# A change to a kernel

A Trainium2 kernel in raw Bass. Each change is traced through the code before it is run; then its result is given, and at the end why.

## The inputs

From the reference program:

~~~python
kernel_name = 'mk_cond_seq_d4_seqx_r4_6dd6c8'
~~~

The reference program's inputs, by name, type and shape:

~~~text
x: float32 [8, 256, 288]
cond_1152: float32 [8, 288]
L0_cond_w_adaln: float32 [288, 1728]
L0_cond_b_adaln: float32 [1728]
L0_cond_w_qkv: float32 [288, 864]
L0_cond_b_qkv: float32 [864]
L0_cond_w_proj: float32 [288, 288]
L0_cond_b_proj: float32 [288]
L0_cond_w_gate: float32 [288, 4]
L0_cond_w1: float32 [4, 288, 1152]
L0_cond_b1: float32 [4, 1152]
L0_cond_w2: float32 [4, 1152, 288]
L0_cond_b2: float32 [4, 288]
L1_cond_qkv_w: float32 [288, 864]
L1_cond_qkv_b: float32 [864]
L1_cond_proj_w: float32 [288, 288]
L1_cond_proj_b: float32 [288]
L1_cond_fc1_w: float32 [288, 1152]
L1_cond_fc1_b: float32 [1152]
L1_cond_fc2_w: float32 [1152, 288]
L1_cond_fc2_b: float32 [288]
L1_cond_ada_w: float32 [288, 1728]
L1_cond_ada_b: float32 [1728]
L2_cond_W_qkv: float32 [288, 864]
L2_cond_b_qkv: float32 [864]
L2_cond_W_proj: float32 [288, 288]
L2_cond_b_proj: float32 [288]
L2_cond_W_fc1: float32 [288, 1152]
L2_cond_b_fc1: float32 [1152]
L2_cond_W_fc2: float32 [1152, 288]
L2_cond_b_fc2: float32 [288]
L2_cond_W_ada: float32 [288, 1728]
L2_cond_b_ada: float32 [1728]
L3_cond_P: float32 [288, 64]
L3_cond_W: float32 [2016, 288]
L3_cond_b: float32 [2016]
~~~

## The kernel

This version passes the check below. Parts that the changes do not touch are left out, as marked.

~~~python
from contextlib import ExitStack
import numpy as np
import concourse.bass as bass
from concourse import mybir
F32 = mybir.dt.float32
F16 = mybir.dt.float16
ALU = mybir.AluOpType
ACT = mybir.ActivationFunctionType
AX = mybir.AxisListType
B, T, C, NH, HD, HID, NE = 8, 256, 288, 16, 18, 1152, 4
NT = B * T // 128
WS = 64.0
QS = float(HD) ** -0.5
EPS = 1e-6
D = 64
NSQ = 12
# ... lines 17 to 23 stand in the diff
    if x is None:
        return
    if isinstance(x, list):
# ... lines 27 to 30 left out
class Step(dict):
    def __init__(self, kind, sem, first, value, fields):
        super().__init__(fields)
        self.kind, self.sem, self.first, self.value, self.end = kind, sem, first, value, 0.0
    def at(self, k):
        return (self.sem, self.first + k)
# ... lines 37 to 41 left out
class Ring:
    def __init__(self, items):
        self.items, self.free = items, [[] for _ in items]
    def take(self):
        i = min((i for i, f in enumerate(self.free) if f is not None), key=lambda i: ends(self.free[i]))
        last, self.free[i] = self.free[i], None
        return i, self.items[i], last
    def held(self):
        return all(f is None for f in self.free)
class Waits:
    def __init__(self, engine):
        self.engine, self.seen = engine, {}
    def wait_ge(self, *events):
        top = {}
        for x in flat(list(events)):
            sem, value = x if isinstance(x, tuple) else (x.sem, x.value)
            if self.seen.get(id(sem), 0) < value and (id(sem) not in top or top[id(sem)][1] < value):
                top[id(sem)] = (sem, value)
        for sem, value in top.values():
            self.seen[id(sem)] = value
            self.engine.wait_ge(sem, value)
# ... lines 63 to 68 left out
        free = sorted((f for f in ring.free if f is not None), key=ends)
# ... lines 70 to 76 left out
def slot(ring):
    return slots(ring, 1)
def two(ring):
    return slots(ring, 2)
def part(g, n):
    for _ in range(n):
# ... lines 83 to 87 left out
    for _ in g:
        pass
def program(nc, I, out, scr_ada, scr_v, scr_o, scr_w1, scr_w2):
    ctx = ExitStack()
    with ctx:
        def sb(name, shape, dt=F32):
            return ctx.enter_context(nc.sbuf_tensor(name, shape, dt))
# ... lines 95 to 100 left out
        pe, dve, act, pool, sp = (Lane(n) for n in ("pe", "dve", "act", "pool", "sp"))
        newest = [0.0]
        def do(lane, kind, cost, raises=None, incs=1, **fields):
            name = raises or kind
            s = sem(name)
            st = Step(kind, s, counts[name], counts[name] + incs, fields)
            counts[name] += incs
            lane.clock = max(lane.clock, max((ends(v) for v in fields.values() if isinstance(v, (Step, list))), default=0.0) + LAT) + cost
            st.end = lane.clock + (LANDS.get(kind, 2.2) if incs >= 16 else FILL if lane is pe else 0.0)
            newest[0] = max(newest[0], st.end)
            lane.steps.append(st)
            return st
        def sooner(before, *choices):
            at = ends(before)
            return min(choices, key=lambda x: max(x[0].clock, at) + x[1])
        def mm_cost(n, cols, wide=1):
# ... lines 117 to 123 left out
        XT = sb("XT", [128, 5, NT * 128], F16)
        W1 = sb("W1", [128, 5, HID], F16)
        W2 = sb("W2", [128, 19, C], F16)
        WQ = sb("WQ", [128, 5, 3 * C], F16)
# ... lines 128 to 136 stand in the diff
        QT = [sb(f"QT{i}", [128, 8, 256], F16) for i in range(2)]
        KT = [sb(f"KT{i}", [128, 8, 256], F16) for i in range(2)]
# ... lines 139 to 144 left out
        TM = [sb(f"TM{i}", [128, C]) for i in range(2)]
        ONES = sb("ONES", [128, 128], F16)
        CT = sb("CT", [96, 3, B])
        CS = sb("CS", [96, 3, 32])
        PLUS = sb("PLUS", [96, 2])
        OSM = sb("OSM", [96, 2 * C])
        OS = [OSM[:, i * C:(i + 1) * C] for i in range(2)]
        IDF = sb("IDF", [128, 128])
        IDH = sb("IDH", [128, 128], F16)
# ... lines 154 to 159 left out
        NM = sb("NM", [128, 2, 2, 8], F16)
# ... lines 161 to 178 left out
        UT = sb("UT", [128, C])
        WU = sb("WU", [128, 5, D], F16)
        OT = sb("OT", [128, 4, 256])
# ... lines 182 to 204 left out
        YL = [over([2, C]) for _ in range(2)]
# ... lines 206 to 208 left out
        QF, KF = ([z[u][:, :, :].rearrange("p a b -> p (a b)") for u in range(2)] for z in (QT, KT))
        VF = [V32[u][:, :, :, :].rearrange("p a b c -> p (a b) c") for u in range(2)]
        Z = [STG[i][0:D, 0:256] for i in range(3)]
        MB = [STG[i][0:D, 256:256 + C] for i in range(3)]
        OUT = [STG[i][:, 544:544 + 2 * C].rearrange("p (a c) -> p a c", c=C) for i in range(3)]
        STG += [H[:, :, :, :].rearrange("p a b c -> p (a b c)")[:, 2304 * i:2304 * i + 2304].bitcast(F32) for i in range(4)]
# ... lines 215 to 221 stand in the diff
        TR = [[] for _ in range(NT)]
        consts = do(pool, "consts", 8.0, incs=1)
        xt_ones = do(dve, "xt_ones", 2.5)
        dconsts = do(dve, "dconsts", 2.0, after=consts)
        c_in = do(sp, "c_in", 0.1, incs=16)
        x_in = [do(act, "x_in", 0.1, incs=16, raises=f"x_in{q}", q=q) for q in range(4)]
        for t in range(NT):
            XW[t] = [x_in[t // 4]]
# ... lines 230 to 236 stand in the diff
                some = range(min(wide, total - k))
                yield from slots(rSTG, len(some))
                held = [rSTG.take() for _ in some]
                bufs = tuple(i for i, _, _ in held)
                ld = [do(sp, "cond_in", 0.1, raises=f"stg{i}", incs=16 + 16 * len(some) * (g == 0), bufs=bufs, g=g,
                         w=w_v[:, :, (k + g) * C:(k + g + 1) * C], bias=tuple(bias[(k + x) * C:(k + x + 1) * C] for x in some), free=free) for g, (i, _, free) in enumerate(held)]
                yield
                yield from slot(rP)
                _, j, pf = rP.take()
                m = do(pe, "cond_mm", mm_cost(3, C, 4), bufs=bufs, j=j, src=ld, silu=silu, free=pf)
                yield [m]
                o, _, of = rOS.take()
                a = do(dve, "cond_add", 0.45, bufs=bufs, j=j, o=o, plus=plus(k, len(some)), mm=m, src=ld, free=of)
                rP.free[j] = [a]
# ... lines 251 to 259 stand in the diff
            cond_done.append(stores)
        def split_cols(dst, before, w, cols, scales, bias, eager=False):
# ... lines 262 to 267 left out
            for blk in range(3):
# ... lines 269 to 271 left out
                i, ld = loads[blk]
                fin = []
                for a, b, s in scales:
                    if blk < 2:
                        x = do(act, "w_hi", 0.2 + (b - a) * 0.00085, dst=dst, blk=blk, a=a, b=b, scale=s, i=i, src=ld, free=before)
                        y = do(dve, "w_lo", 0.1 + (b - a) * 0.0011, dst=dst, blk=blk, a=a, b=b, scale=s, i=i, src=ld, hi=x, free=before)
# ... lines 278 to 287 stand in the diff
                    fin.append(do(dve, "w_zero", 0.45, dst=dst, cols=cols, free=before))
                rSTG.free[i] = fin
# ... lines 290 to 359 left out
        def hold(kind):
# ... lines 361 to 364 left out
            turns["now"] = turns["last"] = kind
        def release():
            turns["now"] = None
# ... lines 368 to 389 stand in the diff
                t = 2 * b + n
# ... lines 391 to 415 stand in the diff
            tok["v", b] = [do(sp, "tv_in", 0.1, raises=f"tv_in{u}", incs=32, u=u, b=b, src=o, free=v32_rd[u])]
            made = dict(q=[], k=[])
# ... lines 418 to 434 left out
        def maxima_tokens(b):
# ... lines 436 to 438 left out
            def maxima(first):
                for c in range(first, 4, 2):
                    yield from two(rP)
                    _, j, pf = rP.take()
                    _, j2, pf2 = rP.take()
# ... lines 444 to 460 left out
            mt_rd[0] = [t2]
            tok["qk", 1, b] = [made["q"], made["k"], t2]
# ... lines 463 to 480 stand in the diff
                tok["ind"] = [do(dve, "ind_on", 0.3, free=[*qb_rd])]
            wr_q, wr_k, wr_v, full_q, full_k = [], [], [], [], []
# ... lines 483 to 535 left out
        def maxima_rows(L, b):
# ... lines 537 to 540 left out
            def maxima(first):
                for c in range(first, 8, 2):
                    yield from two(rP)
                    _, j, pf = rP.take()
                    _, j2, pf2 = rP.take()
# ... lines 546 to 562 left out
            mt_rd[0] = [t2]
            tok["qk", L, b] = [wr_q, wr_k, t2]
# ... lines 565 to 578 stand in the diff
                rE1.free[i] = [m]
                return m
            yield from hold("exp")
            for c in range(5):
                if c < 4:
                    yield from two(rP)
                    _, j, pf = rP.take()
                    _, j2, pf2 = rP.take()
# ... lines 587 to 619 left out
        def settle_tokens(b):
# ... lines 621 to 643 left out
            rE1.free[raw] = list(outs)
            tok["o", 1, b] = outs
# ... lines 646 to 659 stand in the diff
            def exps(c, s, js, m, ef):
                tables("exp")
# ... lines 662 to 666 left out
            def av(g, s, j, jf, ready):
# ... lines 668 to 736 left out
        def finish(L, b):
# ... lines 738 to 744 stand in the diff
            ms_ = []
            for n in range(2):
# ... lines 747 to 761 left out
                rTM.free[k] = [p]
                XW[t], XR[t] = [p], []
# ... lines 764 to 771 stand in the diff
                    yield from slot(rP)
# ... lines 773 to 781 left out
        def gates(c4):
            lg = [tok["lg", t] for t in range(4 * c4, 4 * c4 + 4)]
            top = do(dve, "g_top", 0.45, incs=2, c=c4, lg=lg, free=tok.get("cw"))
# ... lines 785 to 985 left out
        def rotated(first):
# ... lines 987 to 989 left out
            for b in range(first, B, 2):
# ... lines 991 to 1016 left out
                rSTG.free[i] = [m, do(sp, "out", 0.1, raises=f"out{i}", incs=16, i=i, b=b, src=ds)]
                yield
# ... lines 1019 to 1025 stand in the diff
        class Stream:
            def __init__(self):
# ... lines 1028 to 1137 left out
        def bank(st):
            return P[st["j"]]
        def half(st):
# ... lines 1141 to 1152 stand in the diff
        def _(e):
            q = Waits(e)
            def products(o, pairs_, st):
                for k, (l, r) in enumerate(pairs_):
                    ins = e.matmul(o, l, r, start=k == 0, stop=k == len(pairs_) - 1)
# ... lines 1158 to 1163 stand in the diff
                    for g, i in enumerate(st["bufs"]):
                        ins = e.matmul(bank(st)[32 * g:32 * g + 32, 0:C], CS[:, k, :], STG[i][0:96, k * C:(k + 1) * C], start=k == 0, stop=k == 2,
                                       tile_position=(0, 32 * g))
                ins.then_inc(st.sem)
            def xb_T(st):
                (j, j2), y = st["js"], st["y"]
                q.wait_ge(consts, st["full"], st["free"])
                for n in range(2):
# ... lines 1172 to 1174 left out
                    ins = e.transpose(P[j2][0:32, 128 * n:128 * n + 128], y[:, n, 256:C], IDF[:, :])
                ins.then_inc(st.sem)
            def qkv_mm(st):
                q.wait_ge(st["x"], st["w"], st["free"])
                products(bank(st)[:, 0:C], rows_by(st["t"], WQ, st["s"] * C, (st["s"] + 1) * C), st)
            def tqk_T(st):
# ... lines 1181 to 1331 left out
            def u_T(st):
                q.wait_ge(st["src"], st["free"])
                for k in range(3):
                    src = UT[0:D, k * 128:(k + 1) * 128] if k < 2 else NP[:, :, :].rearrange("p a b -> p (a b)")
                    ins = e.transpose(bank(st)[:, k * D:(k + 1) * D], src, IDF[0:D, 0:D])
                ins.then_inc(st.sem)
            def m_mm(st):
                b = st["b"]
                sl = slice(64 * (b % 2), 64 * (b % 2) + 64)
                q.wait_ge(st["e"], st["u"], st["free"])
                e.matmul(bank(st)[0:D, 0:C], st["cur"][sl, b // 2, 1, :], UT[sl, :], start=True, stop=True).then_inc(st.sem)
            def zr_mm(st):
                b = st["b"]
                q.wait_ge(st["x"], st["u"], st["free"])
                products(bank(st)[0:D, 0:256], [(WU[:, w, :], XT[:, x, b * 256:(b + 1) * 256]) for x, w in PRODUCTS], st)
            def r_mm(st):
# ... lines 1348 to 1354 stand in the diff
                work[st.kind](st)
        @block.vector
        def _(e):
            q = Waits(e)
            def d_consts(st):
                q.wait_ge(consts)
# ... lines 1361 to 1380 left out
            def ones_rows(st):
# ... lines 1382 to 1388 left out
            def cond_add(st):
                n, plus = 32 * len(st["bufs"]), st["plus"]
                Bb = STG[st["bufs"][0]][0:n, 3 * C:4 * C]
                q.wait_ge(st["mm"], st["src"], st["free"])
                e.scalar_tensor_tensor(out=OS[st["o"]][0:n, :], in0=bank(st)[0:n, 0:C], scalar=0.0 if plus is None else PLUS[0:n, plus:plus + 1], in1=Bb,
                                       op0=ALU.add, op1=ALU.add).then_inc(st.sem)
            def w_lo(st):
                a, b, blk, v = st["a"], st["b"], st["blk"], STG[st["i"]]
                q.wait_ge(st["hi"], st["src"], st["free"])
# ... lines 1398 to 1407 stand in the diff
            def w2_lo(st):
# ... lines 1409 to 1411 left out
                q.wait_ge(st["hi"], st["src"], st["free"])
                e.scalar_tensor_tensor(out=l, in0=S, scalar=WS, in1=h, op0=ALU.mult, op1=ALU.subtract).then_inc(st.sem)
            def w2_blo(st):
                Sb = STG[st["i"]][:, 3 * C:4 * C]
                q.wait_ge(st["hi"], st["src"])
                e.scalar_tensor_tensor(out=W2[32:64, 18, :], in0=Sb[32:64, :], scalar=WS, in1=W2[32:64, 18, :], op0=ALU.mult, op1=ALU.subtract).then_inc(st.sem)
            def x_lo(st):
# ... lines 1419 to 1427 stand in the diff
                e.bn_stats(STS[st["w"]][:, st["n"], :], X[:, st["t"], :]).then_inc(st.sem)
            def ln_aggr(st):
# ... lines 1430 to 1443 stand in the diff
                z = QB[st["n"]]
                q.wait_ge(st["hi"])
                e.scalar_tensor_tensor(out=z[:, :, 18:36], in0=heads_of(st), scalar=1.0 / WS, in1=z[:, :, 0:18], op0=ALU.mult, op1=ALU.subtract).then_inc(st.sem)
            def k_lo(st):
                z = KB[st["n"]]
                q.wait_ge(st["hi"])
# ... lines 1450 to 1499 left out
            def top(st):
# ... lines 1501 to 1511 left out
            def av_norm(st):
                n = st["n"]
                q.wait_ge(st["src"], st["rec"], st["free"])
                e.tensor_tensor(YO[:, n, :].rearrange("p (h d) -> p h d", d=HD), turned_heads(st)[:, :, 0:HD],
# ... lines 1516 to 1522 stand in the diff
            def gate_views(st):
                return [LG[:, 4 * st["c"]:4 * st["c"] + 4, :], CWA[:, 4 * st["c"]:4 * st["c"] + 4, :], CWM[:, :, :]]
# ... lines 1525 to 1603 left out
                q.wait_ge(st["src"], st["at"], (st.sem, st.first) if st.first else None)
# ... lines 1605 to 1653 left out
            def u_out(st):
                ps = bank(st)
# ... lines 1656 to 1661 left out
            def wu_lo(st):
                p3 = bank(st)[:, 0:3 * D].rearrange("p (k n) -> p k n", k=3)
                q.wait_ge(st["hi"])
                e.scalar_tensor_tensor(out=WU[:, 3:5, :], in0=p3[:, 0:2, :], scalar=WS, in1=WU[:, 0:2, :], op0=ALU.mult, op1=ALU.subtract).then_inc(st.sem)
                e.scalar_tensor_tensor(out=WU[64:128, 2, :], in0=p3[64:128, 2, :], scalar=WS, in1=WU[64:128, 2, :], op0=ALU.mult, op1=ALU.subtract).then_inc(st.sem)
                q.wait_ge(st.at(2))
                e.memset(WU[96:128, 2, :], 0.0).then_inc(st.sem)
# ... lines 1669 to 1676 stand in the diff
                        v_rows=v_rows, n_low=n_low, n_first=n_first, n_copy=n_copy, p_add=p_add, p_copy=p_copy, z_out=z_out, u_out=u_out, wu_lo=wu_lo, r_add=r_add)
            for st in dve.steps:
                work[st.kind](st)
        @block.scalar
        def _(e):
            q = Waits(e)
            def xin(st):
                k = 4 * st["q"]
                e.dma_start(X[:, k:k + 4, :], x_v[:, k:k + 4, :]).then_inc(st.sem, 16)
            def silu_(st):
                q.wait_ge(st["src"], st["zero"])
                e.activation(CS[:, :, 0:B], CT[:, :, :], ACT.Silu).then_inc(st.sem)
            def w_hi(st):
                a, b = st["a"], st["b"]
                q.wait_ge(st["src"], st["free"])
                e.activation(st["dst"][:, st["blk"], a:b], STG[st["i"]][:, a:b], ACT.Copy, scale=st["scale"]).then_inc(st.sem)
            def w_hi3(st):
                a, b, z = st["a"], st["b"], st["rows"]
                q.wait_ge(st["src"], st["free"])
                e.activation(st["dst"][0:z, 2, a:b], STG[st["i"]][0:z, a:b], ACT.Copy, scale=st["scale"]).then_inc(st.sem)
            def w_bias(st):
                a, b = st["a"], st["b"]
                q.wait_ge(st["lo"])
                e.activation(st["dst"][96:97, 2, a:b], STG[st["i"]][96:97, a:b], ACT.Copy, scale=st["scale"]).then_inc(st.sem)
            def w2_hi(st):
                c = st["c"]
                q.wait_ge(st["src"], st["free"])
                e.activation(W2[:, 6 * c:6 * c + 5:2, :], STG[st["i"]][:, 0:3 * C].rearrange("p (m n) -> p m n", m=3), ACT.Copy, scale=WS).then_inc(st.sem)
# ... lines 1705 to 1716 stand in the diff
                e.activation(YL[w][:, 0, :], X[:, 2 * b, :], ACT.Identity, scale=RSS[w][:, 1, 0:1], bias=RSS[w][:, 0, 0:1])
                e.activation(YL[w][:, 1, :], X[:, 2 * b + 1, :], ACT.Identity, scale=RSS[w][:, 1, 1:2], bias=RSS[w][:, 0, 1:2]).then_inc(st.sem)
            def tv(st):
                q.wait_ge(st["src"], st["free"])
                e.activation(V1[:, st["n"], :], bank(st)[:, 0:C], ACT.Copy, scale=1.0 / WS).then_inc(st.sem)
# ... lines 1722 to 1785 left out
            def wu_hi(st):
                q.wait_ge(st["src"])
                e.activation(WU[:, 0:3, :], bank(st)[:, 0:3 * D].rearrange("p (k n) -> p k n", k=3), ACT.Copy, scale=WS).then_inc(st.sem)
            def m_out(st):
                q.wait_ge(st["src"], st["free"])
                e.activation(MB[st["i"]], bank(st)[0:D, 0:C], ACT.Copy).then_inc(st.sem)
# ... lines 1792 to 1798 stand in the diff
                work[st.kind](st)
        @block.gpsimd
        def _(e):
            q = Waits(e)
            s_fill = sem("fill")
            def consts_(st):
# ... lines 1805 to 1821 left out
            def ln_eps(st):
# ... lines 1823 to 1825 left out
                e.tensor_scalar(RSS[w][:, 0, :], MVS[w][:, :, 1], EPS, None, ALU.add).then_inc(st.sem)
            def ln_pow(st):
                w = st["w"]
                q.wait_ge(consts, st["src"])
                e.tensor_tensor(RSS[w][:, 1, :], RSS[w][:, 0, :], PH[:, :], ALU.pow).then_inc(st.sem)
            def ln_mean(st):
# ... lines 1832 to 1841 stand in the diff
                e.tensor_tensor(X[:, t, :], X[:, t, :], TM[st["k"]][:, :], ALU.add).then_inc(st.sem)
            def h_lo(st):
                m = st["m"]
                q.wait_ge(st["src"], st["free"])
                e.tensor_tensor(H[:, m, 1, :], G32[st["gi"]][:, :], H[:, m, 0, :], ALU.subtract).then_inc(st.sem)
# ... lines 1847 to 1850 left out
            def hh_root(st):
                q.wait_ge(st["src"], st["half"])
# ... lines 1853 to 1859 stand in the diff
        @block.sync
        def _(e):
            q = Waits(e)
            def cin(st):
                e.dma_start(CT[:, :, :], I["cT"].rearrange("(k p) b -> p k b", p=96)).then_inc(st.sem, 16)
            def pin(st):
                e.dma_start(AT[:, :], I["PT"]).then_inc(st.sem, 16)
            def cond_in(st):
                g, bufs = st["g"], st["bufs"]
                q.wait_ge(st["free"])
                e.dma_start(STG[bufs[g]][0:96, 0:3 * C].rearrange("p (k n) -> p k n", k=3), st["w"]).then_inc(st.sem, 16)
                if g == 0:
                    for x, bias in enumerate(st["bias"]):
# ... lines 1873 to 1879 stand in the diff
                q.wait_ge(st["free"])
                if blk < 2:
                    e.dma_start(S[:, 0:cols], w[blk * 128:(blk + 1) * 128, :]).then_inc(st.sem, 16)
                else:
                    for g in range(3):
                        e.dma_start(S[32 * g:32 * g + 32, 0:cols], w[256:288, :]).then_inc(st.sem, 16)
                    if st["bias"] is not None:
                        e.dma_start(S[96:128, 0:cols], st["bias"].partition_broadcast(32)).then_inc(st.sem, 16)
            def w2_in(st):
                i = st["i"]
                q.wait_ge(st["free"])
                e.dma_start(STG[i][:, 0:3 * C].rearrange("p (m n) -> p m n", m=3), st["w"]).then_inc(st.sem, 16)
                if st["c"] == 0:
                    e.dma_start(STG[i][:, 3 * C:4 * C], st["bias"].partition_broadcast(128)).then_inc(st.sem, 16)
            def w_keep(st):
                q.wait_ge(st["full"])
                e.dma_start(st["dst"], st["src"][:, :, :]).then_inc(st.sem, 16)
# ... lines 1897 to 1908 stand in the diff
                e.dma_start(G2[:, :, :], scr_ada[st["L"], 2 * c:2 * c + 2, 5 * C:6 * C].partition_broadcast(128)).then_inc(st.sem, 16)
            def top_row(st):
# ... lines 1911 to 1914 left out
            def wp1_in(st):
# ... lines 1916 to 1919 left out
                e.dma_start(WP1[HD:HD + 1, 0, :], st["bias"].rearrange("(a n) -> a n", a=1)).then_inc(st.sem, 16)
            def tv_out(st):
                q.wait_ge(st["src"])
                e.dma_start(scr_o[st["b"]].rearrange("(n p) c -> p n c", n=2), V1[:, :, :]).then_inc(st.sem, 16)
            def tv_in(st):
# ... lines 1925 to 1928 left out
            def t_row(st):
# ... lines 1930 to 1933 left out
            def v_in(st):
# ... lines 1935 to 1939 left out
            def u_dup(st):
                q.wait_ge(st["src"])
                e.dma_start(UT[D:2 * D, :], UT[0:D, :]).then_inc(st.sem, 16)
            def out_(st):
# ... lines 1944 to 1951 stand in the diff
                e.wait_ge(sems[name], counts[name])
# ... lines 1953 to 1955 left out
def layouts(inp):
    def r(a, *s):
        return np.ascontiguousarray(a).reshape(*s)
    I = {"x": r(inp["x"], B * T, C), "cT": np.ascontiguousarray(np.asarray(inp["cond_1152"]).T)}
# ... lines 1960 to 1963 left out
        L, n = k[:2], k[8:]
# ... lines 1965 to 1978 left out
    scr_ada = nc.dram_tensor("scr_ada", (3, B, 6 * C), F32, kind="Internal").ap()
# ... lines 1980 to 1992 left out
~~~

## The check

Each version is built for the chip and then run in the instruction-level simulator with its race detector on. The run must end, and the outputs must be finite and agree with the reference within bounds. A version can fail by a data race, a semaphore race, a deadlock, NaN or inf, wrong values, a read of memory that it has not written, or a refusal by the build. The simulator fills memory that was never written with NaN and refuses most reads of bytes that still belong to an earlier tile. The race detector takes semaphore waits and drains, with what follows from them, as order. Queue order serves between TensorE's matmuls and transposes, except in the row-tile case below; on another engine it does not order a compute instruction's write after an earlier compute instruction's read, whatever the distance. It also counts as data races, when nothing orders them, two engines on one PSUM bank and 32-partition quadrant, reads included; two matmuls from different row tiles of one tiling mode into one bank and quadrant; and two Pool instructions in which different Q7 cores both read or both write the same 16 partitions, the cores being counted from each operand's start partition. A wait on an engine's compute instruction covers its earlier compute instructions. Most reads of SBUF or PSUM bytes last written under another tensor's name are refused, padding included.

## Change 1, to the kernel above

~~~diff
--- before.py
+++ after.py
@@ -17,7 +17,7 @@
 AR = 12800
 PRODUCTS = [(0, 0), (1, 1), (2, 2), (3, 0), (4, 1), (0, 3), (1, 4)]
 LAT, FILL, TAB = 0.08, 0.15, 1.3
-LANDS = dict(w_back=6.0, w_keep=5.8, ad_in=3.9, ae_in=4.3, g2_in=4.0, x_in=7.5, w_in=5.0, w2_in=6.0, cond_in=5.0, tv_in=3.3)
+LANDS = dict(w_back=6.0, w_keep=5.8, g1_in=3.3, g2_in=4.0, x_in=7.5, w_in=5.0, w2_in=6.0, cond_in=5.0, tv_in=3.3)
 AHEAD = 3
 SLACK, BIAS = -0.3, 0.2
 def flat(x):
@@ -128,9 +128,9 @@
         WP = sb("WP", [128, 5, C], F16)
         WG = sb("WG", [128, 5, NE], F16)
         STG = [sb(f"STG{i}", [128, 1152]) for i in range(3)]
-        ADB = sb("ADB", [128, 10 * C])
-        AD1 = [ADB[:, 2 * i * C:(2 * i + 2) * C] for i in range(2)]
-        AD2 = [ADB[:, (4 + 3 * i) * C:(7 + 3 * i) * C] for i in range(2)]
+        G1 = sb("G1", [128, 2, C])
+        SC = sb("SC", [128, 3, 6, 3, B])
+        FULL = [sb(f"FULL{i}", [128, 3, 256]) for i in range(2)]
         G2 = sb("G2", [128, 2, C])
         H = sb("H", [128, 9, 2, 512], F16)
         ARENA = sb("ARENA", [128, AR], F16)
@@ -215,7 +215,7 @@
         P = [ctx.enter_context(nc.psum_tensor(f"P{i}", [128, 512], F32))[:, :] for i in range(8)]
         rP = Ring(range(8))
         rYL = [Ring([0]), Ring([1])]
-        rE, rE1, rTM, rG, rOS, rSTG = Ring([0, 1]), Ring(range(4)), Ring([0, 1]), Ring([0, 1]), Ring([0, 1]), Ring(range(7))
+        rE, rE1, rTM, rF, rG, rOS, rSTG = Ring([0, 1]), Ring(range(4)), Ring([0, 1]), Ring([0, 1]), Ring([0, 1]), Ring([0, 1]), Ring(range(7))
         XW = [[] for _ in range(NT)]
         XR = [[] for _ in range(NT)]
         TW = [[] for _ in range(NT)]
@@ -230,7 +230,7 @@
         silu = do(act, "silu", 0.5, src=c_in, zero=xt_ones)
         tok = {}
         cond_done = []
-        def cond_rows(w, bias, n, dst, plus, name, wide):
+        def cond_rows(w, bias, n, dst, plus, name, wide, L=None):
             w_v = w.rearrange("(k p) n -> p k n", p=96)
             stores, total = [], n // C
             for k in range(0, total, wide):
@@ -251,9 +251,23 @@
                 for i in bufs:
                     rSTG.free[i] = [m, a]
                 yield [a]
-                s = do(sp, "cond_out", 0.1, raises=f"os{o}", incs=16 * len(some), o=o, dst=tuple(dst[:, (k + g) * C:(k + g + 1) * C] for g in some), src=a)
-                rOS.free[o] = [s]
-                stores = [x for x in stores if x.sem is not s.sem] + [s]
+                last = []
+                some = [g for g in some if L is None or k + g in (2, 5)]
+                if some:
+                    last.append(do(sp, "cond_out", 0.1, raises=f"os{o}", incs=16 * len(some), o=o, gs=tuple(some), dst=tuple(dst[:, (k + g) * C:(k + g + 1) * C] for g in some), src=a))
+                    stores = [x for x in stores if x.sem is not last[0].sem] + last
+                if L is not None:
+                    yield from slot(rP)
+                    _, j, pf = rP.take()
+                    m = do(pe, "cond_T", 0.4, o=o, n=32 * len(bufs), j=j, src=a, free=pf)
+                    rOS.free[o] = last + [m]
+                    yield [m]
+                    c = do(act, "cond_cols", 0.65, L=L, k=k, n=len(bufs), j=j, src=m)
+                    rP.free[j] = [c]
+                    for g in range(len(bufs)):
+                        tok["cols", L, k + g] = c
+                else:
+                    rOS.free[o] = last
                 for g in some:
                     tok[name, k + g] = list(stores)
                 yield
@@ -278,10 +292,9 @@
                         fin += [x, y]
                     else:
                         x = do(act, "w_hi3", 0.2 + (b - a) * 0.00085, dst=dst, rows=96 if bias is None else 128, a=a, b=b, scale=s, i=i, src=ld, free=before)
-                        y = do(dve, "w_lo3", 0.1 + (b - a) * 0.0011, dst=dst, p=64, a=a, b=b, scale=s, i=i, src=ld, hi=x)
+                        y = do(dve, "w_lo3", 0.1 + (b - a) * 0.0011, dst=dst, rows=32 if bias is None else 64, a=a, b=b, scale=s, i=i, src=ld, hi=x)
                         fin += [x, y]
                         if bias is not None:
-                            y = do(dve, "w_lo3", 0.1 + (b - a) * 0.0011, dst=dst, p=96, a=a, b=b, scale=s, i=i, src=ld, hi=x)
                             x = do(act, "w_bias", 0.2 + (b - a) * 0.00085, dst=dst, a=a, b=b, scale=s, i=i, src=ld, lo=y)
                             fin += [x, y]
                 if blk == 2 and bias is None:
@@ -368,22 +381,22 @@
         def copy(kind, c_act, c_dve, **fields):
             lane, c = sooner([v for v in fields.values() if isinstance(v, (Step, list))], (act, c_act), (dve, c_dve))
             return do(lane, kind, c, raises=f"{kind}_{lane.name}", **fields)
-        def to_columns(b, y, full, mixed=False):
+        def to_columns(b, y, full):
             yield from two(rP)
             _, j, pf = rP.take()
             _, j2, pf2 = rP.take()
-            m = do(pe, "xb_T", 0.7, y=y, js=(j, j2), full=full, free=[pf, pf2])
+            m = do(pe, "xb_T", 0.8, y=y, js=(j, j2), full=full, free=[pf, pf2])
             yield [m]
             before = TR[2 * b] + TR[2 * b + 1]
-            hi = do(act, "x_hi", 1.0, b=b, mixed=mixed, js=(j, j2), src=m, free=before)
+            hi = do(act, "x_hi", 1.0, b=b, js=(j, j2), src=m, free=before)
             yield [hi]
-            lo = do(dve, "x_lo", 1.3, b=b, mixed=mixed, js=(j, j2), src=m, hi=hi, free=before)
+            lo = do(dve, "x_lo", 1.35, b=b, js=(j, j2), src=m, hi=hi, free=before)
             rP.free[j], rP.free[j2] = [hi, lo], [hi, lo]
             for t in (2 * b, 2 * b + 1):
                 TW[t], TR[t] = [xt_ones, hi, lo], []
             tok["read"] = [m]
             yield
-        def layernorm(w, L, b, sc, sh, rows, mixed=False, ask=None):
+        def layernorm(w, L, b, sc, sh, mixed=False):
             i, _, free = rYL[w].take()
             aggr = []
             for n in range(2):
@@ -391,25 +404,37 @@
                 s = do(dve, "ln_stats", 0.45, w=w, n=n, t=t, x=XW[t], free=tok.get(("st", w)))
                 aggr.append(do(dve, "ln_aggr", 0.18, w=w, n=n, src=s, free=tok.get(("mv", w))))
             tok["st", w] = list(aggr)
-            p = do(pool, "ln_eps", 0.6, w=w, src=aggr, free=tok.get(("mv", w)))
+            p = do(pool, "ln_eps", 0.74, w=w, src=aggr, free=tok.get(("mv", w)))
             p = do(pool, "ln_pow", 0.8, w=w, src=p)
-            p = do(pool, "ln_mean", 0.4, raises="ln_pow", w=w, src=p)
+            p = do(pool, "ln_mean", 0.35, raises="ln_pow", w=w, src=p)
             yield
             z = do(act, "ln_z", 1.2, w=w, b=b, power=p, x=[XW[2 * b], XW[2 * b + 1]], free=free)
             for t in (2 * b, 2 * b + 1):
                 XR[t] = XR[t] + [z]
             tok["mv", w] = [z]
             yield
-            while (("ada", L), 1) not in tok:
+            yield from two(rP)
+            _, j, pf = rP.take()
+            _, j2, pf2 = rP.take()
+            m = do(pe, "xb_T", 0.8, y=YL[w], js=(j, j2), full=z, free=[pf, pf2])
+            rYL[w].free[0] = [m]
+            yield [m]
+            while ("cols", L, sc) not in tok or rF.held():
                 yield "wait"
-            s = do(dve, "ln_scale", 0.76, w=w, sc=sc, src=z, rows=rows or ask())
-            yield
-            lane, cost = sooner([s], (pool, 1.5), (dve, 0.76))
-            r = do(lane, "ln_shift", cost, raises=f"ln_shift_{lane.name}", w=w, sh=sh, src=s)
-            yield
-            yield from to_columns(b, YL[w], r, mixed)
-            rYL[w].free[0] = tok["read"]
-            tok["lnd"] = [r]
+            _, i, ff = rF.take()
+            cols = [tok["cols", L, sc], tok["cols", L, sh]]
+            before = TR[2 * b] + TR[2 * b + 1]
+            f = copy("full", 1.1 + BIAS, 1.15, L=L, b=b, sc=sc, sh=sh, mixed=mixed, i=i, js=(j, j2), src=m, cols=cols, free=ff)
+            rP.free[j], rP.free[j2] = [f], [f]
+            yield [f]
+            hi = copy("m_hi", 0.95 + BIAS, 0.75, b=b, i=i, src=f, free=before)
+            yield [hi]
+            lane, cost = sooner([hi], (pool, 2.3), (dve, 1.35))
+            lo = do(lane, "m_lo", cost, raises=f"m_lo_{lane.name}", b=b, i=i, src=hi, free=before)
+            rF.free[i] = [lo]
+            for t in (2 * b, 2 * b + 1):
+                TW[t], TR[t] = [xt_ones, hi, lo], []
+            yield
         def prep_tokens(b, u, wr_v, full_q, full_k):
             o = do(sp, "tv_out", 0.1, incs=16, b=b, src=wr_v)
             v1_rd[0] = [o]
@@ -463,18 +488,14 @@
             yield
         qt_rd, kt_rd, v32_rd = [[], []], [[], []], [[], []]
         qb_rd, kb_rd, nm_rd, mt_rd, v1_rd = [[], []], [[], []], [[]], [[]], [[]]
-        ad_rd, ae_rd = [[], []], [[], []]
+        g1_rd = [[], []]
         flags = set()
         def prep(L, b):
             if L:
                 yield from ms.wait(L - 1, b)
             u = b % 2
-            def ask():
-                return do(sp, "ad_in", 0.1, raises=f"ad{u}", incs=16, u=u, L=L, b=b, free=ad_rd[u], src=tok[("ada", L), 1])
-            rows = ask() if (("ada", L), 1) in tok else None
-            yield
-            yield from layernorm(0, L, b, AD1[u][:, C:2 * C], AD1[u][:, 0:C], rows, L == 1, ask)
-            ad_rd[u] = list(tok["lnd"])
+            yield
+            yield from layernorm(0, L, b, 1, 0, L == 1)
             if L == 2 and b == 0:
                 tok["ind"] = [do(dve, "ind_off", 0.15, free=[*qb_rd])]
             if L == 1 and b == 0:
@@ -565,14 +586,14 @@
             yield
         ot_rd, dn_rd, yo_rd = [[]], [[]], [[]]
         def attend_tokens(b):
-            while ("qk", 1, b) not in tok or ae_rd[b % 2] is None:
+            while ("qk", 1, b) not in tok or g1_rd[b % 2] is None or (("ada", 1), 2) not in tok:
                 yield "wait"
             u = b % 2
             if b == 0:
                 for i in range(4):
                     rE1.free[i] = list(rE.free[i // 2])
-            tok["ad", b] = do(sp, "ae_in", 0.1, raises=f"ae{u}", incs=16, u=u, L=1, b=b, free=ae_rd[u], src=tok[("ada", 1), 4])
-            ae_rd[u] = None
+            tok["g1", b] = do(sp, "g1_in", 0.1, raises=f"g1_{u}", incs=16, u=u, L=1, b=b, free=g1_rd[u], src=tok[("ada", 1), 2])
+            g1_rd[u] = None
             late, sums, raw = None, None, None
             def product(c, i, ready, j, jf, js, jsf):
                 m = do(pe, "t_av", 1.05, u=u, c=c, i=i, j=j, js=js, e=ready, free=[jf, jsf], v=tok["v", b])
@@ -646,14 +667,14 @@
             ot_rd[0] = None
             yield
         def attend(L, b):
-            while ("qk", L, b) not in tok or ae_rd[b % 2] is None:
+            while ("qk", L, b) not in tok or g1_rd[b % 2] is None or (("ada", L), 2) not in tok:
                 yield "wait"
             u = b % 2
             if L == 2 and b == 0:
                 for i in range(2):
                     rE.free[i] = [rE1.free[2 * i], rE1.free[2 * i + 1]]
-            tok["ad", b] = do(sp, "ae_in", 0.1, raises=f"ae{u}", incs=16, u=u, L=L, b=b, free=ae_rd[u], src=tok[("ada", L), 4])
-            ae_rd[u] = None
+            tok["g1", b] = do(sp, "g1_in", 0.1, raises=f"g1_{u}", incs=16, u=u, L=L, b=b, free=g1_rd[u], src=tok[("ada", L), 2])
+            g1_rd[u] = None
             turned = []
             def scores(c, s, js, before):
                 return do(pe, "s_mm", 0.33, u=u, c=c, js=js, qk=tok["qk", L, b], free=before)
@@ -738,7 +759,7 @@
             while ("o", L, b) not in tok:
                 yield "wait"
             u = b % 2
-            rows = tok["ad", b]
+            rows = tok["g1", b]
             if L != 1:
                 yield from to_columns(b, YO, tok["o", L, b])
                 yo_rd[0] = tok["read"]
@@ -764,8 +785,8 @@
                 yield "free" if n == 0 else None
             if L == 1:
                 ot_rd[0] = ms_
-            yield from layernorm(1, L, b, AD2[u][:, 2 * C:3 * C], AD2[u][:, C:2 * C], rows)
-            ae_rd[u] = [tok["lnd"], v]
+            g1_rd[u] = [v]
+            yield from layernorm(1, L, b, 4, 3)
             if L == 0:
                 for n in range(2):
                     t = 2 * b + n
@@ -1019,7 +1040,7 @@
         cond_done_v = [None]
         def ada(L):
             w, b = LW[L]["a"]
-            yield from cond_rows(I[w], I[b], 6 * C, scr_ada[L], lambda k, n: 1 if k in (0, 3) else 0 if k == 4 else None, ("ada", L), 3 if L == 0 else 2)
+            yield from cond_rows(I[w], I[b], 6 * C, scr_ada[L], lambda k, n: 1 if k in (0, 3) else 0 if k == 4 else None, ("ada", L), 2, L)
         def vrows():
             yield from cond_rows(I["L3_WT"], I["L3_bp"], 11 * C, scr_v, lambda k, n: None, "v_rows", 2)
             cond_done_v[0] = cond_done[-1]
@@ -1141,12 +1162,14 @@
             return P[st["j"]].bitcast(F16)
         def columns(st):
             b, (j, j2) = st["b"], st["js"]
-            sl = slice(256 * b, 256 * b + 256)
-            if not st["mixed"]:
-                return [(slice(0, 2), P[j].rearrange("p (k t) -> p k t", k=2))], P[j2][0:32, 0:256], sl
-            return [(k, P[j][:, 256 * k:256 * k + 256].rearrange("p (e g a) -> p g e a", e=2, a=4)) for k in range(2)], P[j2][0:32, 0:256].rearrange("p (e g a) -> p g e a", e=2, a=4), sl
-        def like(st, x):
-            return x.rearrange("p (g e a) -> p g e a", e=2, a=4) if st["mixed"] else x
+            return P[j].rearrange("p (k t) -> p k t", k=2), P[j2][0:32, 0:256], slice(256 * b, 256 * b + 256)
+        def modulated(st, dst):
+            b, (j, j2) = st["b"], st["js"]
+            for k, n in enumerate((128, 128, 32)):
+                o, x = dst(k, n), P[j][:, 256 * k:256 * k + 256] if k < 2 else P[j2][0:32, 0:256]
+                if st["mixed"]:
+                    o, x = o.rearrange("p (g e a) -> p g e a", e=2, a=4), x.rearrange("p (e g a) -> p g e a", e=2, a=4)
+                yield o, x, SC[0:n, st["L"], st["sc"], k, b:b + 1], SC[0:n, st["L"], st["sh"], k, b:b + 1]
         def quads(st):
             return P[st["j"]].rearrange("p (q k n) -> p q k n", q=4, k=2)
         @block.tensor
@@ -1158,6 +1181,12 @@
                 ins.then_inc(st.sem)
             def rows_by(t, w, a, b):
                 return [(XT[:, x, t * 128:(t + 1) * 128], w[:, y, a:b]) for x, y in PRODUCTS]
+            def cond_T(st):
+                n = st["n"]
+                q.wait_ge(consts, st["src"], st["free"])
+                for k, z in enumerate((128, 128, 32)):
+                    ins = e.transpose(bank(st)[0:z, 64 * k:64 * k + n], OS[st["o"]][0:n, 128 * k:128 * k + z], IDF[0:n, 0:n])
+                ins.then_inc(st.sem)
             def cond_mm(st):
                 q.wait_ge(st["src"], st["silu"], st["free"])
                 for k in range(3):
@@ -1348,7 +1377,7 @@
                 n = st["n"]
                 q.wait_ge(st["z"], st["m"], st["free"])
                 e.matmul(bank(st)[:, 0:C], Z[st["i"]][:, n * 128:(n + 1) * 128], MB[st["i"]], start=True, stop=True).then_inc(st.sem)
-            work = dict(cond_mm=cond_mm, xb_T=xb_T, qkv_mm=qkv_mm, tqk_T=tqk_T, t_top_mm=t_top_mm, t_top_T=t_top_T, t_s=t_s, t_av=t_av, t_bc=t_bc, t_proj=t_proj, qk_T=qk_T, top_mm=top_mm, top_T=top_T, s_mm=s_mm, av=av, o_T=o_T, proj_mm=proj_mm,
+            work = dict(cond_mm=cond_mm, cond_T=cond_T, xb_T=xb_T, qkv_mm=qkv_mm, tqk_T=tqk_T, t_top_mm=t_top_mm, t_top_T=t_top_T, t_s=t_s, t_av=t_av, t_bc=t_bc, t_proj=t_proj, qk_T=qk_T, top_mm=top_mm, top_T=top_T, s_mm=s_mm, av=av, o_T=o_T, proj_mm=proj_mm,
                         gate_mm=gate_mm, up_mm=up_mm, down_mm=down_mm, pairs=pairs, hh_mm=hh_mm, v_T=v_T, v_gram=v_gram, n_T=n_T, n_sq=n_sq,
                         p_mm=p_mm, p_T=p_T, z_mm=z_mm, u_mm=u_mm, u_T=u_T, m_mm=m_mm, zr_mm=zr_mm, r_mm=r_mm)
             for st in pe.steps:
@@ -1398,10 +1427,10 @@
                 e.scalar_tensor_tensor(out=st["dst"][:, 3 + blk, a:b], in0=v[:, a:b], scalar=st["scale"], in1=st["dst"][:, blk, a:b],
                                        op0=ALU.mult, op1=ALU.subtract).then_inc(st.sem)
             def w_lo3(st):
-                a, b, p, v = st["a"], st["b"], st["p"], STG[st["i"]]
-                l = st["dst"][p:p + 32, 2, a:b]
+                a, b, z = st["a"], st["b"], 64 + st["rows"]
+                l = st["dst"][64:z, 2, a:b]
                 q.wait_ge(st["hi"], st["src"])
-                e.scalar_tensor_tensor(out=l, in0=v[p:p + 32, a:b], scalar=st["scale"], in1=l, op0=ALU.mult, op1=ALU.subtract).then_inc(st.sem)
+                e.scalar_tensor_tensor(out=l, in0=STG[st["i"]][64:z, a:b], scalar=st["scale"], in1=l, op0=ALU.mult, op1=ALU.subtract).then_inc(st.sem)
             def w_zero(st):
                 q.wait_ge(st["free"])
                 e.memset(st["dst"][96:128, 2, 0:st["cols"]], 0.0).then_inc(st.sem)
@@ -1419,9 +1448,25 @@
                 main, tail, sl = columns(st)
                 high, low, same = (XT[32 * k:32 * k + 32, 2, sl] for k in range(3))
                 q.wait_ge(st["src"], st["hi"], st["free"])
-                for k, part_ in main:
-                    e.tensor_tensor(like(st, XT[:, 3:5, :][:, k, sl]), part_, like(st, XT[:, 0:2, :][:, k, sl]), ALU.subtract)
-                e.tensor_tensor(like(st, low), tail, like(st, high), ALU.subtract)
+                e.tensor_tensor(XT[:, 3:5, sl], main, XT[:, 0:2, sl], ALU.subtract)
+                e.tensor_tensor(low, tail, high, ALU.subtract)
+                e.tensor_copy(same, high).then_inc(st.sem)
+            def full(st):
+                q.wait_ge(st["src"], st["cols"], st["free"])
+                for o, x, sc, sh in modulated(st, lambda k, n: FULL[st["i"]][0:n, k, :]):
+                    ins = e.tensor_scalar(o, x, sc, sh, ALU.mult, ALU.add)
+                ins.then_inc(st.sem)
+            def m_hi(st):
+                sl = slice(256 * st["b"], 256 * st["b"] + 256)
+                q.wait_ge(st["src"], st["free"])
+                e.tensor_copy(XT[:, 0:2, sl], FULL[st["i"]][:, 0:2, :])
+                e.tensor_copy(XT[0:32, 2, sl], FULL[st["i"]][0:32, 2, :]).then_inc(st.sem)
+            def m_lo(st):
+                sl = slice(256 * st["b"], 256 * st["b"] + 256)
+                high, low, same = (XT[32 * k:32 * k + 32, 2, sl] for k in range(3))
+                q.wait_ge(st["src"], st["free"])
+                e.tensor_tensor(XT[:, 3:5, sl], FULL[st["i"]][:, 0:2, :], XT[:, 0:2, sl], ALU.subtract)
+                e.tensor_tensor(low, FULL[st["i"]][0:32, 2, :], high, ALU.subtract)
                 e.tensor_copy(same, high).then_inc(st.sem)
             def ln_stats(st):
                 q.wait_ge(st["x"], st["free"])
@@ -1430,14 +1475,6 @@
                 w, n = st["w"], st["n"]
                 q.wait_ge(st["src"], st["free"])
                 e.bn_aggr(MVS[w][:, n, :], STS[w][:, n, :]).then_inc(st.sem)
-            def ln_scale(st):
-                y = YL[st["w"]]
-                q.wait_ge(st["src"], st["rows"])
-                e.tensor_tensor(y, y, st["sc"].unsqueeze(1).broadcast_to([128, 2, C]), ALU.mult).then_inc(st.sem)
-            def ln_shift(st):
-                y = YL[st["w"]]
-                q.wait_ge(st["src"])
-                e.tensor_tensor(y, y, st["sh"].unsqueeze(1).broadcast_to([128, 2, C]), ALU.add).then_inc(st.sem)
             def heads_of(st):
                 return bank(st)[:, 0:C].rearrange("p (h d) -> p h d", d=HD)
             def q_lo(st):
@@ -1516,7 +1553,7 @@
                                 DN[:, n, :].unsqueeze(2).broadcast_to([128, NH, HD]), ALU.mult).then_inc(st.sem)
             def proj_gate(st):
                 q.wait_ge(st["src"], st["rows"], st["free"])
-                e.scalar_tensor_tensor(out=TM[st["k"]][:, :], in0=bank(st)[:, 0:C], scalar=1.0 if st["L"] == 1 else 1.0 / WS, in1=AD2[st["u"]][:, 0:C], op0=ALU.mult, op1=ALU.mult).then_inc(st.sem)
+                e.scalar_tensor_tensor(out=TM[st["k"]][:, :], in0=bank(st)[:, 0:C], scalar=1.0 if st["L"] == 1 else 1.0 / WS, in1=G1[:, st["u"], :], op0=ALU.mult, op1=ALU.mult).then_inc(st.sem)
             def logits(st):
                 q.wait_ge(st["src"])
                 e.tensor_scalar(LG[:, st["t"], :], bank(st)[:, 0:NE], 1.0 / WS, None, ALU.mult).then_inc(st.sem)
@@ -1669,8 +1706,8 @@
             def r_add(st):
                 q.wait_ge(st["src"], st["x"], st["free"])
                 e.tensor_tensor(OUT[st["i"]][:, st["n"], :], bank(st)[:, 0:C], X[:, st["t"], :], ALU.add).then_inc(st.sem)
-            work = dict(dconsts=d_consts, cond_add=cond_add, w_lo=w_lo, w_lo3=w_lo3, w_zero=w_zero, w2_lo=w2_lo, w2_blo=w2_blo, xt_ones=ones_rows, x_lo=x_lo,
-                        ln_stats=ln_stats, ln_aggr=ln_aggr, ln_scale=ln_scale, ln_shift=ln_shift, q_lo=q_lo, k_lo=k_lo, v=v, qt=qt, kt=kt, top=top,
+            work = dict(dconsts=d_consts, cond_add=cond_add, w_lo=w_lo, w_lo3=w_lo3, w_zero=w_zero, w2_lo=w2_lo, w2_blo=w2_blo, xt_ones=ones_rows, x_lo=x_lo, full=full, m_hi=m_hi, m_lo=m_lo,
+                        ln_stats=ln_stats, ln_aggr=ln_aggr, q_lo=q_lo, k_lo=k_lo, v=v, qt=qt, kt=kt, top=top,
                         ot=ot, av_rec=av_rec, av_norm=av_norm, ind_on=ind_on, ind_off=ind_off, tv=tv, tq=tq, tk=tk, t_top=t_top, t_out=t_out, t_rec=t_rec, t_norm=t_norm,
                         proj_gate=proj_gate, logits=logits, g_top=g_top, g_mix=g_mix,
                         h_lo=h_lo, down_gate=down_gate, skew=skew, e_copy=e_copy, e_poly=e_poly, e_sum=e_sum, e_sq=e_sq, hh_step=hh_step, hh_v=hh_v,
@@ -1705,12 +1742,27 @@
             def w2_bias(st):
                 q.wait_ge(st["src"], st["free"])
                 e.activation(W2[:, 18, :], STG[st["i"]][:, 3 * C:4 * C], ACT.Copy, scale=WS).then_inc(st.sem)
+            def cond_cols(st):
+                k, n = st["k"], st["n"]
+                ps = bank(st)[:, 0:192].rearrange("p (q s r) -> p s q r", q=3, s=2)
+                q.wait_ge(st["src"])
+                e.activation(SC[:, st["L"], k:k + n, 0:2, :], ps[:, :, 0:2, 0:B], ACT.Copy)
+                e.activation(SC[0:32, st["L"], k:k + n, 2, :], ps[0:32, :, 2, 0:B], ACT.Copy).then_inc(st.sem)
             def x_hi(st):
                 main, tail, sl = columns(st)
                 q.wait_ge(st["src"], st["free"])
-                for k, part_ in main:
-                    e.activation(like(st, XT[:, 0:2, :][:, k, sl]), part_, ACT.Copy)
-                e.activation(like(st, XT[0:32, 2, sl]), tail, ACT.Copy).then_inc(st.sem)
+                e.activation(XT[:, 0:2, sl], main, ACT.Copy)
+                e.activation(XT[0:32, 2, sl], tail, ACT.Copy).then_inc(st.sem)
+            def m_hi(st):
+                sl = slice(256 * st["b"], 256 * st["b"] + 256)
+                q.wait_ge(st["src"], st["free"])
+                e.activation(XT[:, 0:2, sl], FULL[st["i"]][:, 0:2, :], ACT.Copy)
+                e.activation(XT[0:32, 2, sl], FULL[st["i"]][0:32, 2, :], ACT.Copy).then_inc(st.sem)
+            def full(st):
+                q.wait_ge(st["src"], st["cols"], st["free"])
+                for o, x, sc, sh in modulated(st, lambda k, n: FULL[st["i"]][0:n, k, :]):
+                    ins = e.activation(o, x, ACT.Identity, scale=sc, bias=sh)
+                ins.then_inc(st.sem)
             def ln_z(st):
                 w, b = st["w"], st["b"]
                 q.wait_ge(st["power"], st["x"], st["free"])
@@ -1792,7 +1844,7 @@
             def zr_out(st):
                 q.wait_ge(st["src"], st["free"])
                 e.activation(Z[st["i"]], bank(st)[0:D, 0:256], ACT.Copy, scale=1.0 / WS).then_inc(st.sem)
-            work = dict(x_in=xin, silu=silu_, w_hi=w_hi, w_hi3=w_hi3, w_bias=w_bias, w2_hi=w2_hi, w2_bias=w2_bias, x_hi=x_hi, ln_z=ln_z,
+            work = dict(x_in=xin, silu=silu_, w_hi=w_hi, w_hi3=w_hi3, w_bias=w_bias, w2_hi=w2_hi, w2_bias=w2_bias, x_hi=x_hi, m_hi=m_hi, full=full, cond_cols=cond_cols, ln_z=ln_z,
                         tv=tv, tq=tq, tk=tk, t_top_out=t_top_out, t_out=t_out, t_exp=t_exp, q_hi=q_hi, k_hi=k_hi, v=v, qt=qt, kt=kt, ot=ot, top_out=top_out, exps=exps, g_exp=g_exp, gelu=gelu,
                         hh_row=hh_row, wu_hi=wu_hi, m_out=m_out, zr_out=zr_out)
             for st in act.steps:
@@ -1832,10 +1884,13 @@
                 w = st["w"]
                 q.wait_ge(st["src"])
                 e.tensor_tensor(RSS[w][:, 0, :], NMS[w][:, :], RSS[w][:, 1, :], ALU.mult).then_inc(st.sem)
-            def ln_shift(st):
-                y = YL[st["w"]]
-                q.wait_ge(st["src"])
-                e.tensor_tensor(y, y, st["sh"].unsqueeze(1).broadcast_to([128, 2, C]), ALU.add).then_inc(st.sem)
+            def m_lo(st):
+                sl = slice(256 * st["b"], 256 * st["b"] + 256)
+                high, low, same = (XT[32 * k:32 * k + 32, 2, sl] for k in range(3))
+                q.wait_ge(st["src"], st["free"])
+                e.tensor_tensor(XT[:, 3:5, sl], FULL[st["i"]][:, 0:2, :], XT[:, 0:2, sl], ALU.subtract)
+                e.tensor_tensor(low, FULL[st["i"]][0:32, 2, :], high, ALU.subtract)
+                e.tensor_copy(same, high).then_inc(st.sem)
             def x_add(st):
                 t = st["t"]
                 q.wait_ge(st["src"], st["x"], st["free"])
@@ -1853,7 +1908,7 @@
                 e.tensor_tensor(N2[:, 1:2], N2[:, 0:1], HP[:, :], ALU.pow).then_inc(st.sem)
             def ut0(st):
                 e.memset(UT[0:D, :], 0.0).then_inc(st.sem)
-            work = dict(consts=consts_, ln_eps=ln_eps, ln_pow=ln_pow, ln_mean=ln_mean, ln_shift=ln_shift, x_add=x_add,
+            work = dict(consts=consts_, ln_eps=ln_eps, ln_pow=ln_pow, ln_mean=ln_mean, m_lo=m_lo, x_add=x_add,
                         h_lo=h_lo, ex0=ex0, hp=hp, hh_root=hh_root, ut0=ut0)
             for st in pool.steps:
                 work[st.kind](st)
@@ -1873,7 +1928,7 @@
                         e.dma_start(STG[bufs[0]][32 * x:32 * x + 32, 3 * C:4 * C], bias.partition_broadcast(32)).then_inc(st.sem, 16)
             def cond_out(st):
                 q.wait_ge(st["src"])
-                for g, dst in enumerate(st["dst"]):
+                for g, dst in zip(st["gs"], st["dst"]):
                     e.dma_start(dst, OS[st["o"]][32 * g:32 * g + B, :]).then_inc(st.sem, 16)
             def w_in(st):
                 S, w, blk, cols = STG[st["i"]], st["w"], st["blk"], st["cols"]
@@ -1897,12 +1952,9 @@
             def w_back(st):
                 q.wait_ge(st["free"], st["saved"])
                 e.dma_start(st["dst"][:, :, :], st["src"]).then_inc(st.sem, 16)
-            def ad_in(st):
+            def g1_in(st):
                 q.wait_ge(st["free"], st["src"])
-                e.dma_start(AD1[st["u"]], scr_ada[st["L"], st["b"], 0:2 * C].partition_broadcast(128)).then_inc(st.sem, 16)
-            def ae_in(st):
-                q.wait_ge(st["free"], st["src"])
-                e.dma_start(AD2[st["u"]], scr_ada[st["L"], st["b"], 2 * C:5 * C].partition_broadcast(128)).then_inc(st.sem, 16)
+                e.dma_start(G1[:, st["u"], :], scr_ada[st["L"], st["b"], 2 * C:3 * C].partition_broadcast(128)).then_inc(st.sem, 16)
             def g2_in(st):
                 c = st["c"]
                 q.wait_ge(st["free"], st["src"])
@@ -1944,8 +1996,8 @@
                 b = st["b"]
                 q.wait_ge(st["src"])
                 e.dma_start(out_v[:, 2 * b:2 * b + 2, :], OUT[st["i"]]).then_inc(st.sem, 16)
-            work = dict(c_in=cin, p_in=pin, cond_in=cond_in, cond_out=cond_out, w_in=w_in, w2_in=w2_in, w_keep=w_keep, w_back=w_back, ad_in=ad_in,
-                        ae_in=ae_in, g2_in=g2_in, top_row=top_row, wp1_in=wp1_in, tv_out=tv_out, tv_in=tv_in, t_row=t_row, v_in=v_in, u_dup=u_dup, out=out_)
+            work = dict(c_in=cin, p_in=pin, cond_in=cond_in, cond_out=cond_out, w_in=w_in, w2_in=w2_in, w_keep=w_keep, w_back=w_back, g1_in=g1_in,
+                        g2_in=g2_in, top_row=top_row, wp1_in=wp1_in, tv_out=tv_out, tv_in=tv_in, t_row=t_row, v_in=v_in, u_dup=u_dup, out=out_)
             for st in sp.steps:
                 work[st.kind](st)
             for name in ("out0", "out1", "out2", "os0", "os1", "tv_out", "w1_keep", "w2_keep"):
~~~

### Trace

1. The hunks in order.
- `LANDS`: `g1_in` replaces `ad_in` and `ae_in`; cost model only.
- `ADB`/`AD1`/`AD2` give way to `G1`, `SC` [128,3,6,3,8] and two `FULL` [128,3,256]; new ring `rF`.
- `cond_rows`: stores only chunks 2 and 5 when `L` is given; adds `cond_T` (PE, `OS` to a bank) and `cond_cols` (ACT, bank to `SC`).
- `split_cols`: the two `w_lo3` steps merge into one over `rows` 32 or 64.
- `to_columns` loses `mixed`.
- `layernorm`: `xb_T` of the unmodulated `YL`, then `full`, `m_hi`, `m_lo` on ACT, DVE or Pool.
- `prep`, `attend*`, `finish`: `g1_in` into `G1`, tracked by `g1_rd`.
- `ada`: width 2 for every layer.
- Engine bodies and `work` tables for the new steps; `cond_out` indexes by `gs`.

2. Does SBUF overflow? Removed: 10·288·4 = 11520 B. Added: `G1` 2304, `SC` 3·6·3·8·4 = 1728, `FULL` 2·3072 = 6144, in all 10176 B. The total shrinks by 1344 B.

3. Chunks of `ada`: total 6, wide 2, so k = 0, 2, 4 and `len(bufs)` = 2.
- `plus(0)` = 1, `plus(2)` = None, `plus(4)` = 0. With widths 3 and 2 sharing `PLUS`, column 1 must carry 1 on partitions 32 to 63 and column 0 on partitions 0 to 31.
- That puts +1 on chunks 1 and 4, the `sc` arguments of `layernorm(0, L, b, 1, 0, …)` and `layernorm(1, L, b, 4, 3)`. The lines that fill `PLUS` are left out.
- `some` filters to [] for k=0, [0] for k=2, [1] for k=4. `cond_out` reads `OS[0:8]` for chunk 2 and `OS[32:40]` for chunk 5 through `zip(st["gs"], st["dst"])`.
- `g1_in` reads `2 * C:3 * C` after `tok[("ada", L), 2]`, which is set at k=2. The `g2_in` source token is left out; `scr_ada` columns `5 * C:6 * C` are still stored.

4. `cond_T`, n = 64, and `cond_cols`.
- Transposes write `bank[0:128, 0:64]`, `[0:128, 64:128]` and `[0:32, 128:192]` from `OS[0:64, …]`, which `cond_add` wrote in rows 0:64 (`src=a`). All three have contraction 64 from partition 0, so one row tile.
- The view `(q s r)` with q=3, s=2 gives r=32: column 64q+32s+r, which is the transpose layout. Reads take q 0:2 on 128 partitions and q=2 on 0:32 only, all written.
- `OS` reuse: `rOS.free[o] = last + [m]` covers both the DMA and the PE reader. Bank reuse: `rP.free[j] = [c]`.
- `SC` regions per (L, chunk) are written once, so there is no write after a read.

5. `full`. It waits on `src=m`, `cols` and `free=ff`. `modulated` takes `SC[0:n, L, sc, k, b:b+1]` with n = 128, 128, 32, bytes written by `cond_cols` under the name `SC`. Both pointer scalars are fp32 and start at partition 0. Only one engine reads banks j and j2, and `rP.free[j], rP.free[j2] = [f], [f]` holds them until then. `rYL[w].free[0] = [m]` makes the next `ln_z` wait for the PE read. The mixed views `p g e a` on both sides match the removed `columns`/`like` pair.

6. Can banks deadlock while `layernorm` waits for `("cols", L, sc)` holding two banks? Streams w=0 and w=1 hold up to four of eight. `cond_T` and `cond_mm` need one at a time. The scheduler in `Stream` is left out. `cols` also reads `tok["cols", L, sh]`: sh=0 is set with sc=1 at k=0, and sh=3 at k=2, before sc=4 at k=4, so the key exists.

7. `FULL` reuse. `rF.free[i] = [lo]`, and `lo` waits on `src=hi`, so both readers finish before the next `full`. `TW[t]` holds `hi` and `lo` for the `XT` readers, and `free=before` covers earlier ones.

8. `w_lo3` merged. With a bias, z = 128: partitions 64:128, both SBUF inputs starting at 64, in the same quadrant. `w_bias` waits on `lo=y`, the merged step, before it rewrites row 96. Without a bias the range is 64:96, as before.

9. `G1` reuse. `g1_rd[u] = [v]`, where `v` is presumably the last `proj_gate` (the lines are left out). A wait on it covers the earlier DVE read, and `g1_in` waits on `free` and `src`.

10. `m_lo` on Pool. `sooner([hi], (pool, 2.3), (dve, 1.35))` picks Pool when the DVE clock runs more than about 0.95 past both the end of `hi` and the Pool clock. DVE carries more steps than Pool, and `layernorm` is called 2·8·3 = 48 times, so at least one Pool placement is likely. Its operands are all SBUF, none in PSUM. The body issues three Pool instructions after a single wait:
- I1 reads `FULL[:, 0:2]` and `XT[:, 0:2, sl]`, and writes `XT[:, 3:5, sl]`, all from partition 0.
- I2 reads `FULL[0:32, 2]` and `high` = `XT[0:32, 2]`, and writes `low` = `XT[32:64, 2]`.
- I3 reads `high` and writes `same` = `XT[64:96, 2]`.

11. Cores counted from each operand's start partition, as the check states.
- Reads: every read operand starts at partition 0, so partitions 0 to 15 go to core 0 and 16 to 31 to core 1 in all three instructions. These agree.
- Writes: I1 writes partitions 32 to 47 with core 2 and 48 to 63 with core 3. I2's output starts at 32, so it writes 32 to 47 with core 0 and 48 to 63 with core 1.
- I3 writes 64 to 79 with core 0, where I1 uses core 4.
- Does anything order I1 against I2 or I3? The lines show `q.wait_ge(st["src"], st["free"])` once at the top and `.then_inc` only on I3, with no wait or drain between them. The Trainium skill, page "GPSIMD Engine Reference", states that consecutive Pool instructions are no barrier between Q7 cores and that a core starts the next instruction while others still write. The byte ranges differ (planes 3:5 against plane 2), yet the check's rule is worded by the 16 partitions, and different cores write partitions 32 to 47 unordered. That is a counted data race.

12. The DVE `m_lo`: I2 has SBUF inputs `FULL[0:32]` and `high`, both in quadrant 0, so the two-input hang condition is not met. Its three instructions write disjoint bytes and read only what `hi` or `full` wrote, behind `src=hi`. The removed `ad_in`/`ae_in` loads have no readers left. `consts` is still awaited in `xb_T` and `cond_T`.

13. Weighing. Indices, banks, rings and semaphores close in steps 3 to 9 and 12. The fault that stands is step 11: it is met on every schedule once one `m_lo` lands on Pool, and that placement is likely but fixed by clocks that cannot be computed from the printed lines. A scheduling stall (step 6) is only possible. The forecast is a data race between the Pool writes of `XT[:, 3:5, sl]` and `low`.

Verdict before the run: it fails with a data race (chance of passing: 33 in 100).

### Result

The version failed with a data race.

~~~text
RaceCondition: Serialization hazard (Pool instruction with Q7 core 2 writing SBUF partitions 32-47 then Pool instruction with Q7 core 0 writing SBUF partitions 32-47): the earlier instruction is Pool instruction #28 and engine Pool is only synchronized with Pool instructions through #27 when the current instruction issues; two Q7 cores both reading, or both writing, the same 16 SBUF partitions at the same time can corrupt data and hang the Pool engine (seen on trn2 hardware). Make the Pool engine wait for the earlier instruction's completion before it issues the current one.
Earlier instruction:
I-19983 :  PL TensorTensor wait:S[s_m_hi_act]>=1 out=[dt.float16@XT_set+6400:[[10240, 128], [2048, 2], [1, 256]]] in=[dt.float32@FULL1_set:[[768, 128], [1, 512]], dt.float16@XT_set+256:[[10240, 128], [2048, 2], [1, 256]]] op=AluOpType.subtract 
Current instruction:
I-19984 :  PL TensorTensor out=[dt.float16@XT_set+332032:[[10240, 32], [1, 256]]] in=[dt.float32@FULL1_set+512:[[768, 32], [1, 256]], dt.float16@XT_set+4352:[[10240, 32], [1, 256]]] op=AluOpType.subtract 
~~~

## Trying a fix

Step 11 found this: I-19983, Pool instruction #28, is its I1 (core 2 on partitions 32-47), and I-19984 is I2 (core 0). Pool needs a wait after I1. Another must follow I3, since later Pool writes from partition 0 meet the same shifted cores.

~~~diff
--- before.py
+++ after.py
@@ -431,5 +431,5 @@
             yield [hi]
             lane, cost = sooner([hi], (pool, 2.3), (dve, 1.35))
-            lo = do(lane, "m_lo", cost, raises=f"m_lo_{lane.name}", b=b, i=i, src=hi, free=before)
+            lo = do(lane, "m_lo", cost, raises=f"m_lo_{lane.name}", incs=2 if lane is pool else 1, b=b, i=i, src=hi, free=before)
             rF.free[i] = [lo]
             for t in (2 * b, 2 * b + 1):
@@ -1889,7 +1889,9 @@
                 high, low, same = (XT[32 * k:32 * k + 32, 2, sl] for k in range(3))
                 q.wait_ge(st["src"], st["free"])
-                e.tensor_tensor(XT[:, 3:5, sl], FULL[st["i"]][:, 0:2, :], XT[:, 0:2, sl], ALU.subtract)
+                e.tensor_tensor(XT[:, 3:5, sl], FULL[st["i"]][:, 0:2, :], XT[:, 0:2, sl], ALU.subtract).then_inc(st.sem)
+                q.wait_ge(st.at(1))
                 e.tensor_tensor(low, FULL[st["i"]][0:32, 2, :], high, ALU.subtract)
                 e.tensor_copy(same, high).then_inc(st.sem)
+                q.wait_ge(st)
             def x_add(st):
                 t = st["t"]
~~~

The first wait orders I1 and all earlier Pool work before I2; the last orders I2 and I3 before any later Pool step. I2 and I3 write different partitions and read with the same cores, so no wait is needed between them. Each Pool step raises its semaphore twice, matching `incs=2`; DVE keeps one. The waits follow their increments, so they cannot block. A second fault hidden behind this early stop remains the main risk. Chance of passing: 77 in 100.

The patched version passed the check.

The pass confirms that, with both waits, no Pool hazard is left in the simulator; the patched version was not run on a chip. The patch cures the fault: `m_lo` stays eligible for Pool, and only the overlap of Pool instructions around I1 and I3 is given up. No run left out only the wait after I3, and the printed lines do not fix which Pool step follows it, so its need is untested. In the forecast, "Each Pool step raises its semaphore twice" is true of the Pool `m_lo` steps, not of every Pool step: `ln_eps`, for one, increments once. The waits that "cannot block" cannot deadlock; each still holds Pool until the awaited instruction completes.

## Why change 1 failed

The deciding rule is the check's: two Pool instructions whose different Q7 cores write the same 16 partitions must be ordered by a semaphore wait or a drain, or by what follows from them, even at disjoint bytes. Before the change, the printed Pool `ln_shift` was one `tensor_tensor` over all of `YL` from partition 0, and the three-part `x_lo` ran on VectorE, outside this rule. The harm on a chip rests on the message's "seen on trn2 hardware".

The trace in hindsight. Step 11 decided it, and it holds. The result settles step 10's doubt: an `m_lo` did land on Pool, for batch 1 with `FULL1`. The stall of step 6 did not appear in the patched version. Step 3 (`PLUS` contents, the `g2_in` token), step 6 (`Stream`), step 9 (`v`) and the 48 calls of step 10 rested on left-out lines. Step 11 did not carry the count on from I3 to the next Pool instruction, which the patched version orders with `q.wait_ge(st)`.

To carry over. When a step is given a Pool version, count Q7 cores from each operand's start partition. Where two Pool instructions, those of other steps included, both write or both read the same 16 partitions with different cores, look for a semaphore wait or a drain that orders them, directly or through other waits, even at disjoint bytes.
